# A change to a kernel

A Trainium2 kernel in raw Bass. Each change is traced through the code before it is run; then its result is given, and at the end why.

## The inputs

The reference program's inputs, by name, type and shape:

~~~text
L0_attn_a_x: float32 [1, 2048, 128]
L0_attn_a_Wq: float32 [128, 128]
L0_attn_a_Wk: float32 [128, 128]
L0_attn_a_Wv: float32 [128, 128]
L0_attn_b_Wq: float32 [128, 128]
L0_attn_b_bq: float32 [128]
L0_attn_b_Wk: float32 [128, 128]
L0_attn_b_bk: float32 [128]
L0_attn_b_Wv: float32 [128, 128]
L0_attn_b_bv: float32 [128]
L0_attn_b_Wp: float32 [128, 128]
L0_attn_b_bp: float32 [128]
L0_ffn_Wr: float32 [128, 8]
L0_ffn_br: float32 [8]
L0_ffn_W1: float32 [8, 128, 512]
L0_ffn_b1: float32 [8, 512]
L0_ffn_W2: float32 [8, 512, 128]
L0_ffn_b2: float32 [8, 128]
L1_attn_a_in_proj_w: float32 [512, 128]
L1_attn_a_conv_w: float32 [256, 1, 4]
L1_attn_a_conv_b: float32 [256]
L1_attn_a_x_proj_w: float32 [64, 256]
L1_attn_a_dt_proj_w: float32 [256, 64]
L1_attn_a_dt_proj_b: float32 [256]
L1_attn_a_A_log: float32 [256]
L1_attn_a_D: float32 [256]
L1_attn_a_out_proj_w: float32 [128, 256]
L1_attn_b_W_DQ: float32 [128, 32]
L1_attn_b_b_DQ: float32 [32]
L1_attn_b_W_UQ: float32 [32, 1024]
L1_attn_b_b_UQ: float32 [1024]
L1_attn_b_W_DKV: float32 [128, 32]
L1_attn_b_b_DKV: float32 [32]
L1_attn_b_W_UK: float32 [32, 1024]
L1_attn_b_b_UK: float32 [1024]
L1_attn_b_W_UV: float32 [32, 1024]
L1_attn_b_b_UV: float32 [1024]
L1_attn_b_W_QR: float32 [32, 256]
L1_attn_b_b_QR: float32 [256]
L1_attn_b_W_KR: float32 [128, 32]
L1_attn_b_b_KR: float32 [32]
L1_attn_b_W_O: float32 [1024, 128]
L1_attn_b_b_O: float32 [128]
L1_ffn_kernel: float32 [128, 128]
L1_ffn_bias: float32 [128]
L1_ffn_a: float32 [128, 16]
L1_ffn_b: float32 [16, 128]
L2_attn_a_W_in: float32 [128, 512]
L2_attn_a_conv_w: float32 [256, 1, 3]
L2_attn_a_conv_b: float32 [256]
L2_attn_a_W_B: float32 [256, 16]
L2_attn_a_W_C: float32 [256, 16]
L2_attn_a_A: float32 [16]
L2_attn_a_D: float32 [256]
L2_attn_a_W_out: float32 [256, 128]
L2_attn_b_wq: float32 [16, 128, 8]
L2_attn_b_bq: float32 [16, 1, 8]
L2_attn_b_wk: float32 [16, 128, 8]
L2_attn_b_bk: float32 [16, 1, 8]
L2_attn_b_wv: float32 [16, 128, 8]
L2_attn_b_bv: float32 [16, 1, 8]
L2_attn_b_wo: float32 [128, 128]
L2_attn_b_bo: float32 [128]
L2_ffn_wi: float32 [512, 128]
L2_ffn_bi: float32 [512]
L2_ffn_wo: float32 [128, 512]
L2_ffn_bo: float32 [128]
L2_ffn_lora_A: float32 [8, 16, 128]
L2_ffn_lora_B: float32 [8, 512, 16]
L2_ffn_gate_w: float32 [8, 128]
L2_ffn_gate_b: float32 [8]
L3_attn_a_Wq: float32 [128, 128]
L3_attn_a_Wk: float32 [128, 128]
L3_attn_a_Wv: float32 [128, 128]
L3_attn_a_Wkl: float32 [128, 128]
L3_attn_a_Wvl: float32 [128, 128]
L3_attn_a_haar_Wk: float32 [4, 8, 8]
L3_attn_a_haar_Wv: float32 [4, 8, 8]
L3_attn_a_haar_scale: float32 [4]
L3_attn_a_Wg: float32 [128, 256]
L3_attn_a_bg: float32 [128]
L3_attn_a_Wgo: float32 [1, 128]
L3_attn_a_bgo: float32 [1]
L3_attn_a_Wo: float32 [128, 128]
L3_attn_a_bo: float32 [128]
L3_attn_b_w_qkv: float32 [128, 384]
L3_attn_b_w_out: float32 [128, 128]
L3_attn_b_b_out: float32 [128]
L3_attn_b_mask_logits: float32 [5]
L3_ffn_gate_w: float32 [128, 8]
L3_ffn_gate_b: float32 [8]
L3_ffn_w1: float32 [8, 128, 512]
L3_ffn_b1: float32 [8, 512]
L3_ffn_w2: float32 [8, 512, 128]
L3_ffn_b2: float32 [8, 128]
~~~

## The kernel

This version passes the check below. Parts that the changes do not touch are left out, as marked.

~~~python
from contextlib import ExitStack
import numpy as np
import concourse.bass as bass
from concourse import mybir
F32 = mybir.dt.float32
BF16 = mybir.dt.bfloat16
ACT = mybir.ActivationFunctionType
ALU = mybir.AluOpType
AX = mybir.AxisListType
P = 128
T = 2048
D = 128
NT = T // P
CW = 512
NC = T // CW
TPC = CW // P
# ... lines 17 to 39 left out
    def sb(self, name, shape, dt=F32):
        return self.stack.enter_context(self.nc.sbuf_tensor(f"{self.name}_{name}", shape, dt))
# ... lines 42 to 47 left out
    def __init__(self, rows, rest, jobs, Vt, Wv, bv=None, turned=None, task=None):
        self.rows, self.rest, self.jobs, self.turned, self.Vt, self.Wv, self.bv, self.task = rows, rest, jobs, turned, Vt, Wv, bv, task
def residual_and_norm(g, pairs=None, bias=None, routed=False, first=False, jobs=(), jobs_ready=None, tables_in=None, heads=None, router=None, tokens=None):
# ... lines 51 to 53 left out
    with Stage(g, "norm") as st:
# ... lines 55 to 61 left out
        XB = 2 if tokens is None else NC
# ... lines 63 to 108 left out
        def first_part(act, n):
            if heads.turned is not None:
                act.wait_ge(turned, n + 1)
                act.activation(part(0, n), of(heads.rest, n), ACT.Identity).then_inc(first_done, 1)
# ... lines 113 to 116 left out
        def less_first(dve, n):
            dve.wait_ge(first_done, n + 1)
            rest = of(heads.rest, n)
            if heads.turned is not None:
                dve.tensor_tensor(rest, rest, part(0, n), ALU.subtract).then_inc(first_less, 1)
# ... lines 122 to 128 left out
        def second_part(act, n):
            act.wait_ge(on_dve if heads.turned is None else first_less, n + 1)
            act.activation(part(1, n), of(heads.rest, n), ACT.Identity).then_inc(second_done, 1)
        def less_second(dve, n):
            dve.wait_ge(second_done, n + 1)
            rest = of(heads.rest, n)
            dve.tensor_tensor(rest, rest, part(1, n), ALU.subtract).then_inc(second_less, 1)
# ... lines 136 to 139 left out
        with nc.Block() as block:
# ... lines 141 to 300 left out
            def _(pool):
# ... lines 302 to 312 left out
                def turn(n):
                    pool.wait_ge(on_dve, 2 * n + 2)
                    pool.tensor_tensor(of(heads.rest, n), of(heads.rest, n), of(heads.turned, n), ALU.add).then_inc(turned, 1)
                def third_part(n):
                    pool.wait_ge(second_less, n + 1)
                    pool.tensor_copy(part(2, n), of(heads.rest, n)).then_inc(third_done, 1)
# ... lines 319 to 495 left out
E_N = 8
# ... lines 497 to 499 left out
def split3(ch, dve, parts, value, rest):
    ch.link(dve.tensor_copy(parts[0], value))
    ch.link(dve.tensor_tensor(rest, value, parts[0], ALU.subtract))
    ch.link(dve.tensor_copy(parts[1], rest))
    ch.link(dve.tensor_tensor(rest, rest, parts[1], ALU.subtract))
    ch.link(dve.tensor_copy(parts[2], rest))
# ... lines 506 to 526 left out
    rows = 19
# ... lines 528 to 577 left out
    at = result_rows(n)
# ... lines 579 to 584 left out
def routed_experts(g, probability, name, b2):
    nc, W, v, X = g.nc, g.W, g.logits, g.X
    tokens, results = g.scratch["tokens"], g.scratch["results"]
    S, PICKS = SLOT_TILES, 2 * NT
    QUARTERS, PARTS = 4, 3
    PQ = PICKS // QUARTERS
    WB, XB, YB, AHEAD = 3, 10, 12, 8
# ... lines 592 to 595 left out
    with Stage(g, "routed") as st:
# ... lines 597 to 608 left out
        both = st.sb("both", [P, E_N, NT], BF16)
        upto, first = st.sb("upto", [P, E_N, NT]), st.sb("first", [P, E_N, NT])
# ... lines 611 to 616 left out
        place = st.sb("place", [P, 2, PICKS])
# ... lines 618 to 653 left out
        with nc.Block() as block:
# ... lines 655 to 804 left out
            def _(dve):
# ... lines 806 to 827 left out
                dve.tensor_tensor(in_tile[:], W["slot_tiles"].unsqueeze(1).to_broadcast([P, PICKS, S]),
                                  place[:, 0, :].unsqueeze(2).to_broadcast([P, PICKS, S]), ALU.is_equal).then_inc(in_tile_ready, 1)
                for q in range(QUARTERS):
# ... lines 831 to 834 left out
                    dve.tensor_tensor(lane[:, n, :], W["lanes"].unsqueeze(1).to_broadcast([P, PQ, P]),
                                      place[:, 1, n].unsqueeze(2).to_broadcast([P, PQ, P]), ALU.is_equal).then_inc(lane_ready, 1)
# ... lines 837 to 869 left out
                if not probability:
                    dve.wait_ge(gates_made, 2)
                    dve.tensor_reduce(gates[:], gate_table[:, 0:PARTS * S].rearrange("p (a s) -> p s a", s=S), AX.X, ALU.add).then_inc(gates_ready, 1)
# ... lines 873 to 902 left out
SETS = 3
ROW = DH + 1
SCALE = 1.0 / float(np.sqrt(DH))
def exp_steps(causal):
    if causal:
        which = [[(j, c, c) for c in range(NC)] for j in range(4)]
        which += [[(4 + i, 1, 1), (4 + i, 2, 2), (4 + i, 3, 3), (12 + i, 3, 4)] for i in range(4)]
        which += [[(8 + i, 2, 2), (8 + i, 3, 3), (9 + i, 2, 5), (9 + i, 3, 4)] for i in (0, 2)]
    else:
        which = [[(j, c, c) for c in range(NC)] for j in range(NT)]
# ... lines 913 to 915 left out
        for j, c, place in tiles:
# ... lines 917 to 922 left out
def max_units(causal):
# ... lines 924 to 926 left out
    whole = [(8 + n, 0, 1024, False) for n in range(8)]
    pairs = [(whole[4 + n], diagonal[(0, 8, 1, 9)[n]]) for n in range(4)]
    pairs += [(diagonal[low + at], diagonal[9 - low + at]) for low in (2, 3, 4) for at in (0, 8)]
    units = []
    while len(units) < 24:
        if len(units) in SINGLES:
# ... lines 933 to 939 left out
class HeadRows:
# ... lines 941 to 950 left out
        self.FILLED = 16 * sets
# ... lines 952 to 963 left out
    def copy_keys(self, eng, a):
        for i, b in enumerate(self.places[1]):
            if a == b:
                eng.dma_start(self.ks[0][DH * i:DH * (i + 1), :], self.k[a][0:DH, :]).then_inc(self.rows_in[0], 16)
# ... lines 968 to 985 left out
    n, at = 3 - a, (0, 3, 5)[a] * DH
# ... lines 987 to 989 left out
    n, at = 3 - a, (0, 3, 5)[a] * DH
# ... lines 991 to 994 left out
    rows = slice(h * DH, (h + 1) * DH)
# ... lines 996 to 1003 left out
def head_loop(g, Vt, attnT, rows, causal):
    nc = g.nc
    groups, S = exp_steps(causal)
# ... lines 1007 to 1009 left out
    units = max_units(causal)
    U = len(units)
    SB, PS = 3, 12
    AHEAD = 7 if causal else 8
# ... lines 1014 to 1025 left out
    with Stage(g, "heads") as st:
# ... lines 1027 to 1038 left out
        m, mrest = st.sb("m", [P, NT]), st.sb("mrest", [P, NT])
        mparts = st.sb("mparts", [P, 3, NT], BF16)
        mT = [st.sb(f"mT{i}", [3 * NT, P], BF16) for i in range(2)]
        m_in = [st.sem(f"m_in{i}") for i in range(SETS)]
# ... lines 1043 to 1062 left out
        with nc.Block() as block:
# ... lines 1064 to 1077 left out
            def _(sp):
# ... lines 1079 to 1090 left out
                def put_maxima(sp, h):
                    sp.wait_ge(ex_done, turned(h) + 1)
                    sp.dma_start(qs[h % SETS][TWICE:SUM_ROWS, :], mT[h % 2][:]).then_inc(m_in[h % SETS], 16)
# ... lines 1094 to 1099 left out
                sp.wait_ge(rows.filled, rows.FILLED)
# ... lines 1101 to 1123 left out
            def _(pe):
                def max_pass(xs):
# ... lines 1126 to 1140 left out
                    for x in xs:
                        _i, _half, w, diag = units[x % U]
                        if diag:
                            pe.matmul(mps[x % 2][:, w - P:w], g.ident_bf[:], g.mask_q[:], start=False, stop=True).then_inc(mx_ready, 1)
                def turn_max(h):
# ... lines 1146 to 1149 left out
                    pe.transpose(sps[e % SB][:, 0:P // 2].bitcast(BF16)[0:3 * NT, :], mparts[:].rearrange("p a t -> p (a t)"),
                                 g.ident_bf[:]).then_inc(sc_ready, 1)
                def scores(h, n, j, c, off, _place):
                    e = entry(h, n)
                    if n == 0:
                        pe.wait_ge(m_in[h % SETS], m_there(h))
# ... lines 1156 to 1161 left out
                    for low in range(0, P if diag else 0, QUAD):
                        ins = pe.matmul(sps[e % SB][low:low + QUAD, 0:P], g.ident_bf[:, low:low + QUAD], g.mask_k[:], start=False, stop=True,
                                        tile_position=(0, low))
                    ins.then_inc(sc_ready, 1)
                def product(h, s):
# ... lines 1167 to 1174 left out
                    for n, j, c, off, place in groups[s]:
                        row = 32 * (c if place < NC else place - NC)
                        p = pslot[(h * S + n) % PS][:, 0:CW - off]
                        if causal and (s == 0 or place >= NC):
# ... lines 1179 to 1186 left out
                while x < U + FIRST // 2:
# ... lines 1188 to 1190 left out
                while x < U + FIRST:
# ... lines 1192 to 1194 left out
                for h in range(HEADS):
                    for s, group in enumerate(groups):
                        for tile_of in group:
                            n = tile_of[0]
                            scores(h, *tile_of)
                            while x < due(h, n):
                                both = causal and x % U not in SINGLES
# ... lines 1202 to 1207 left out
                        late.append((h * S + group[-1][0], (h, s)))
                for _n, which in late:
                    product(*which)
                pe.wait_ge(inverted, 1)
                pe.wait_ge(spread_in, 16)
                pe.wait_ge(mx_taken, HEADS * U)
# ... lines 1214 to 1217 left out
            def _(act):
                def copy_max(h):
                    e = turned(h)
                    act.wait_ge(sc_ready, e + 1)
                    if h >= 2:
                        act.wait_ge(m_in[(h - 2) % SETS], m_there(h - 2))
                    act.activation(mT[h % 2][:], sps[e % SB][:, 0:P // 2].bitcast(BF16)[0:3 * NT, :], ACT.Identity).then_inc(ex_done, 1)
# ... lines 1225 to 1236 left out
                act.dma_start(qs[0][TWICE:SUM_ROWS, :], mT[0][:]).then_inc(m_in[0], 16)
# ... lines 1238 to 1253 left out
            def _(dve):
                def join_max(h):
                    dve.wait_ge(mx_taken, U * (h + 1))
# ... lines 1257 to 1265 left out
                for x in range(HEADS * U):
                    h, u = divmod(x, U)
                    i, half, w, _d = units[u]
# ... lines 1269 to 1294 left out
        rows = HeadRows(mem.enter_context(Stage(g, "head_rows")), SETS, TWICE, g.minus[0:3, :], True)
# ... lines 1296 to 1301 left out
        head_loop(g, Vt, attnT, rows, causal=False)
# ... lines 1303 to 1307 left out
        rows = HeadRows(mem.enter_context(Stage(g, "head_rows")), SETS, TWICE, g.minus[0:3, :], True)
# ... lines 1309 to 1326 left out
        head_loop(g, Vt, attnT, rows, causal=True)
# ... lines 1328 to 1333 left out
        rows = HeadRows(mem.enter_context(Stage(g, "head_rows")), SETS, TWICE, g.minus[0:3, :], True)
# ... lines 1335 to 1373 left out
        head_loop(g, Vt, attnT, rows, causal=False)
# ... lines 1375 to 1400 left out
        both = st.sb("both", [P, 2, DI])
# ... lines 1402 to 1729 left out
def lora_experts(g):
    nc, nT, yT, W, ready = g.nc, g.nT, g.yT, g.W, g.loaded["L2f"]
    BANKS, UNITS = 4, NC * NF
    with ExitStack() as stages:
# ... lines 1734 to 1737 left out
        st = stages.enter_context(Stage(g, "lora"))
# ... lines 1739 to 1748 left out
        with nc.Block() as block:
            @block.tensor
            def _(pe):
# ... lines 1752 to 1767 left out
                def first(u):
# ... lines 1769 to 1789 left out
                for u in range(UNITS):
# ... lines 1791 to 1794 left out
                    first(u)
# ... lines 1796 to 1807 left out
            def _(act):
# ... lines 1809 to 1811 left out
                def relu(u, which, there, done):
# ... lines 1813 to 1816 left out
                    act.activation(hr[which][u % 2][:], hps[u % BANKS][:], ACT.Relu, bias=W["L2f_bi"][:, f:f + 1]).then_inc(done, 1)
# ... lines 1818 to 1826 left out
            def _(dve):
                out = Chain(dve, o_ready)
                def masked(c, which):
                    dve.wait_ge(e_ready, 2 * c + which + 1)
                    dve.tensor_tensor(am[which][:, chunk(c)], aT[:, chunk(c)], eps[:], ALU.mult).then_inc(am_ready, 1)
# ... lines 1832 to 1851 left out
MLA_H, DC, DK = 8, 32, 128
MLA_SCALE = 1.0 / float(np.sqrt(DK + DC))
KC = 2 * DC
TRIPLE = 3 * DC
def latent_attention(g):
    nc, W, ready, nT = g.nc, g.W, g.loaded["L1b"], g.nT
    with Stage(g, "mla_mem") as mem:
        keys = mem.sb("keys", [P, T])
# ... lines 1860 to 1865 left out
        with Stage(g, "mla_loop_mem") as lm:
# ... lines 1867 to 1870 left out
            q_side = [lm.sb(f"q_side{i}", [P, CW], BF16) for i in range(2)]
            minus = lm.sb("minus", [P, P], BF16)
            residual_and_norm(g, *g.pending, jobs=[Job(keys, [(W["L1b_Wk2"], nT)], W["L1b_bk2"]),
                                                   Job(cq, [(W["L1b_Wq"], nT)], W["L1b_bq"])], jobs_ready=ready)
            with Stage(g, "mla_prep") as st:
                vps = st.ps("vps", [P, NT, DC])
                gps = st.ps("gps", [P, MLA_H, DC + 1])
# ... lines 1878 to 1883 left out
                def copies(rows, source):
                    return [(maps[rows, :, :].rearrange("p h (r a) -> p h r a", r=4), source[:, :, 0:DC].unsqueeze(2).to_broadcast([DC, MLA_H, 4, DC])),
                            (tilt[rows, :], source[:, :, DC])]
                with nc.Block() as block:
                    @block.tensor
                    def _(pe):
                        uq, uk, uv, wo = (W[f"L1b_{n}"].rearrange("p (h j) -> p h j", h=MLA_H) for n in ("UQ1T", "UKT", "UVT", "WO"))
                        for h in range(MLA_H):
                            for low in (0, KC):
                                ins = pe.matmul(gps[low:low + DC, h, :], uk[:, h, :], uq[:, h, :], start=True, stop=True, tile_position=(0, low))
                        ins.then_inc(g_ready, 1)
                        for i in range(NT):
                            ins = pe.matmul(vps[:, i, :], nT[:, tile(i)], W["L1b_Wk"][:, 0:DC], start=True, stop=True)
# ... lines 1897 to 1905 left out
                    def _(pool):
                        pool.memset(minus[:], -1.0).then_inc(cleared, 1)
                        for t in q_side:
                            pool.memset(t[:], 0.0).then_inc(cleared, 1)
                        pool.wait_ge(cleared, 3)
                        for c in range(NC):
                            r = slice(DC * c, DC * (c + 1))
                            pool.tensor_copy(queries[r, :], cq[r, chunk(c)]).then_inc(copied, 1)
                    @block.vector
                    def _(dve):
# ... lines 1916 to 1919 left out
                        dve.memset(Vt[:, :, DC:2 * DC], 1.0)
                        dve.memset(rough_q[TRIPLE:TRIPLE + 3, :], 1.0)
                        dve.wait_ge(g_ready, 1)
                        for low in (0, KC):
                            for out, value in copies(slice(low, low + DC), gps[low:low + DC, :, :]):
# ... lines 1925 to 1930 left out
                        dve.tensor_tensor(Vt[:, :, 0:DC], vps[:], W["L1b_bkv"].unsqueeze(1).to_broadcast([P, NT, DC]), ALU.add)
# ... lines 1932 to 1938 left out
                    def _(act):
                        for low in (DC, KC + DC):
                            for out, value in copies(slice(low, low + DC), rope[low:low + DC]):
# ... lines 1942 to 1951 left out
            latent_head_loop(g, kh, queries, rough_q, q_side, minus, keys, maps, tilt, Vt, pc)
        residual_and_norm(g, [(pc[0], Bm[:, 0, :]), (pc[1], Bm[:, 1, :])], ybias[:])
def latent_head_loop(g, kh, queries, rough_q, q_side, minus, keys, maps, tilt, Vt, pc):
    nc = g.nc
    S = NT * 2
    U = NT * 2
    RING = 3
    SLOTS = 6
# ... lines 1960 to 1965 stand in the diff
    DIRECT = 12
    ADDS = DIRECT - 1
    PARTS = 3 * NT
    LASTH = MLA_H - 1
    K_ROWS = TRIPLE + 3
    with Stage(g, "latent_heads") as st:
        ring = [st.ps(f"ring{i}", [P, 2 * CW]) for i in range(RING)]
        ops = st.ps("ops", [P, CW])
        misc = st.ps("misc", [P, CW])
        tps = misc[:, 0:P // 2].bitcast(BF16)
        tilt_rows = misc[:].bitcast(BF16)
        rough_k = [st.sb(f"rough_k{i}", [P, T], BF16) for i in range(2)]
        tiltT = st.sb("tiltT", [PARTS, MLA_H, P], BF16)
# ... lines 1979 to 1981 left out
        STAGED = 2 * (MLA_H - KEPT)
# ... lines 1983 to 1987 left out
        kh_in = [st.sem(f"kh_in{i}") for i in range(3)]
        tilt_rest = pslot[0][:, 0:P].rearrange("p (h t) -> p h t", h=MLA_H)
        tilt_parts = pslot[1][:].bitcast(BF16)[:, 0:MLA_H * PARTS].rearrange("p (h a t) -> p h a t", h=MLA_H, a=3)
# ... lines 1991 to 1997 stand in the diff
        (k_ready, k_copied, k_rounded, k_rest, sc_ready, ex_done, pv_done, z_done, mx_ready, mx_taken, m_split,
         m_turned, m_copied, o_copied, o_out, dve_done, dve_cleared) = (st.sem(n) for n in (
             "k_ready", "k_copied", "k_rounded", "k_rest", "sc_ready", "ex_done", "pv_done", "z_done",
             "mx_ready", "mx_taken", "m_split", "m_turned", "m_copied", "o_copied", "o_out", "dve_done", "dve_cleared"))
        tilt_ready, tilt_split_done, tilt_split, tilt_turned, tilt_scaled, tilt_copied = (st.sem(n) for n in (
            "tilt_ready", "tilt_split_done", "tilt_split", "tilt_turned", "tilt_scaled", "tilt_copied"))
# ... lines 2004 to 2006 left out
        def rows_of(h):
            return pc[h // 4][DC * (h % 4):DC * (h % 4 + 1), :]
        def slot(p, h):
            return pslot[(S * h + p) % SLOTS]
        def sums_done(h):
            return (added_last, 0) if h == LASTH else (added, ADDS * h)
        def taken(eng, p, h):
            if p // 2 < DIRECT:
# ... lines 2015 to 2035 stand in the diff
            return ring[home[place[which]]]
        def bank(which, x):
# ... lines 2038 to 2044 stand in the diff
            if previous[place[which]] is not None:
                pe.wait_ge(*freed[previous[place[which]]])
        def half_of(pair):
            return slice(2 * CW * pair, 2 * CW * (pair + 1))
        def add_pair(eng, h, j, x):
            done, base = sums_done(h)
            eng.wait_ge(ex_done, S * h + 2 * j + x + 1)
            if j > 1:
                eng.wait_ge(done[x], base + j - 1)
            so_far = slot(x, h)[:] if j == 1 else psum[h % 2][:, x, :]
            eng.tensor_tensor(psum[h % 2][:, x, :], so_far, slot(2 * j + x, h)[:], ALU.add).then_inc(done[x], 1)
        with nc.Block() as block:
            @block.sync
            def _(sp):
                def store(sp, h):
                    sp.wait_ge(o_divided, h + 1)
                    for c in range(NC if h + 1 < MLA_H else 2):
# ... lines 2062 to 2074 stand in the diff
                    h, at = KEPT + i // 2, half_of(i % 2)
                    sp.wait_ge(staged_made, 2 * i + 2)
                    sp.dma_start(g.scratch["latent_keys"][h][:, at], staged[i % 4][0:DC, :]).then_inc(staged_out[i % 4], 16)
                    sp.wait_ge(staged_rest, i + 1)
                    sp.dma_start(g.scratch["latent_rough"][h][:, at], staged_rough[i % 4][0:TRIPLE, :]).then_inc(staged_rough_out[i % 4], 16)
# ... lines 2080 to 2088 stand in the diff
                        for i in range(4):
                            sp.wait_ge(staged_rough_out[i], 16 * STAGED // 4)
                    if h + 2 < MLA_H:
                        sp.wait_ge(sc_ready, 2 * S * h + 1)
# ... lines 2093 to 2100 left out
            def _(pool):
                for i in range(STAGED):
                    low = staged_rough[i % 4][DC:KC, :]
                    pool.wait_ge(staged_made, 2 * i + 2)
                    pool.tensor_tensor(low, staged[i % 4][DC:KC, :], low, ALU.subtract).then_inc(staged_rest, 1)
                for i in range(4):
                    pool.wait_ge(staged_rough_out[i], 16 * STAGED // 4)
                for h in range(LASTH):
# ... lines 2109 to 2114 left out
            def _(pe):
                def make_keys(h, pair):
                    wait_for_banks(pe, ("keys", h, pair))
                    for x in range(2):
                        half = slice(KC * x, KC * (x + 1))
                        pe.matmul(bank(("keys", h, pair), x), maps[half, h, :], keys[half, chunk(2 * pair + x)], start=True, stop=True).then_inc(k_ready, 1)
                def max_pair(h, u):
                    i, pair = u % NT, u // NT
                    if i == 0:
                        if h < KEPT:
                            pe.wait_ge(k_rest, 2 * h + pair + 1)
# ... lines 2126 to 2128 left out
                    for x in range(2):
                        ins = pe.matmul(bank(("max", h, u), x), rough_q[0:K_ROWS, tile(i)], rough_k[h % 2][0:K_ROWS, chunk(2 * pair + x)],
                                        start=True, stop=True)
                    ins.then_inc(mx_ready, 1)
                def turn_max(h):
# ... lines 2134 to 2143 stand in the diff
                            pe.wait_ge(kh_in[h % 3], 16 * NC * (h // 3 + (0 if h % 3 < KEPT else 1)))
                    wait_for_banks(pe, ("score", h, p))
                    for x in range(2):
                        c = 2 * (p % 2) + x
                        r = slice(DC * c, DC * (c + 1))
                        pe.matmul(bank(("score", h, p), x), kh[h % 3][r, tile(p // 2)], queries[r, :], start=True, stop=False,
                                  tile_position=(DC * c, 0))
                    for x in range(2):
                        c = 2 * (p % 2) + x
                        r = slice(DC * c, DC * (c + 1))
                        pe.matmul(bank(("score", h, p), x), minus[r, :], q_side[h % 2][r, :], start=False, stop=True,
                                  tile_position=(DC * c, 0)).then_inc(sc_ready, 1)
                def product(h, j):
# ... lines 2157 to 2165 left out
                    if j >= DIRECT:
                        for c in range(NC):
                            pe.matmul(misc[DC * c:DC * (c + 1), :], Vt[:, 0, DC:2 * DC], at[c], start=(j == DIRECT), stop=False,
                                      tile_position=(0, DC * c))
                    for c in range(NC):
                        ins = pe.matmul(ops[DC * c:DC * (c + 1), :], Vt[:, j, 0:DC], at[c], start=(j == 0), stop=(j == NT - 1),
                                        tile_position=(0, DC * c))
                    ins.then_inc(pv_done, 1)
                def denominators(h):
                    done, base = sums_done(h)
                    for x in range(2):
                        pe.wait_ge(done[x], base + ADDS)
                    for c in range(NC):
                        ins = pe.matmul(misc[DC * c:DC * (c + 1), :], Vt[:, 0, DC:2 * DC],
# ... lines 2180 to 2190 stand in the diff
                ins.then_inc(tilt_turned, 1)
                for u in range(2):
                    max_pair(0, u)
                for pair in range(2):
                    make_keys(1, pair)
                for u in range(2, U):
# ... lines 2197 to 2207 stand in the diff
                    for p in range(S):
                        scores(h, p)
                        if p % 2:
                            for unit in maxima_at(h, p - 1):
# ... lines 2212 to 2219 left out
                            denominators(h - 1)
                        if h + 1 < MLA_H and p == TURNED:
                            turn_max(h + 1)
                product(LASTH, NT - 1)
# ... lines 2224 to 2233 stand in the diff
                    act.wait_ge(k_ready, 2 * (2 * KEPT + i + 1))
                    if i == 0:
                        act.wait_ge(tilt_split, 1)
                    if i >= 4:
                        act.wait_ge(staged_rough_out[i % 4], 16 * (i // 4))
                    act.activation(staged_rough[i % 4][0:TRIPLE, :], source[0:TRIPLE, :], ACT.Identity).then_inc(staged_made, 1)
                    if i >= 4:
                        act.wait_ge(staged_out[i % 4], 16 * (i // 4))
                    act.activation(staged[i % 4][0:KC, :], source[0:KC, :], ACT.Identity).then_inc(staged_made, 1)
# ... lines 2243 to 2262 stand in the diff
                act.wait_ge(tilt_scaled, 1)
                for h in range(MLA_H):
                    for p in range(S):
                        n = S * h + p
# ... lines 2267 to 2281 left out
                take_product(LASTH)
                act.wait_ge(o_divided, MLA_H)
                for c in range(2, NC):
                    act.dma_start(rows_of(LASTH)[:, chunk(c)], osb[DC * c:DC * (c + 1), :]).then_inc(o_late, 16)
                act.wait_ge(o_late, 32)
            @block.vector
            def _(dve):
                LINKS = 6
                def split_tilt():
                    dve.wait_ge(tilt_ready, 1)
                    value = ops[:, 0:MLA_H * NT].rearrange("p (t h) -> p h t", h=MLA_H)
                    ch = Chain(dve, tilt_split_done)
                    split3(ch, dve, [tilt_parts[:, :, a, :] for a in range(3)], value, tilt_rest)
                    dve.nop().then_inc(tilt_split, 1)
# ... lines 2296 to 2302 stand in the diff
                    dve.tensor_reduce(mx[:, u % NT, u // NT:u // NT + 1], pair_of(("max", h, u))[:], AX.X, ALU.max).then_inc(mx_taken, 1)
                def split_max(h):
# ... lines 2305 to 2311 stand in the diff
                    at = misc[:, piece * CW // 4:(piece + 1) * CW // 4]
                    dve.reciprocal(at, at).then_inc(o_inverted, 1)
                def divide(h):
# ... lines 2315 to 2317 left out
                dve.memset(mparts[:], 0.0).then_inc(dve_cleared, 1)
                split_tilt()
                for pair in range(2):
                    rest_of_keys(0, pair)
                dve.wait_ge(dve_cleared, 1)
                for u in range(2):
                    maximum(0, u)
                for pair in range(2):
# ... lines 2326 to 2334 stand in the diff
                        if p % 2:
                            for q in (p - 1, p):
                                for unit in maxima_at(h, q):
                                    maximum(*unit)
                                    if unit[1] == U - 1:
                                        split_max(unit[0])
                        if h == LASTH and LAG <= p < 2 * DIRECT + LAG and (p - LAG) // 2:
# ... lines 2342 to 2349 left out
                for piece in range(4):
                    invert(LASTH, piece)
                divide(LASTH)
# ... lines 2353 to 2363 left out
NINE_IN = 16 * 4
LOCAL_SETS = 5
DIRECT = 2
DIRECT_IN = 16 * 6
LOCAL_FILLED = 4
def local_head_loop(g, Vt, attnT, rows_of):
# ... lines 2370 to 2372 left out
    LEAD, LAG = 8, 2
    def rows_there(h):
        first = DIRECT_IN if h % LOCAL_SETS < DIRECT else NINE_IN + (16 if h % LOCAL_SETS == LOCAL_FILLED else 0)
        return first + NINE_IN * (h // LOCAL_SETS)
    def m_there(h):
        return 16 * (h // LOCAL_SETS + 1)
    def due(n):
        return min(N, n + 1 + G + LEAD, G + 2 + 2 * (n + 1))
    TURN_AT = {2: 1, 4: 2}
    TURN_AT.update({G * h - 5: h for h in range(3, HEADS)})
    with Stage(g, "local_heads") as st:
# ... lines 2384 to 2395 left out
        mrest = st.sb("mrest", [P, NT])
        mparts = st.sb("mparts", [P, 3, NT], BF16)
        mT = [st.sb(f"mT{i}", [3 * NT, P], BF16) for i in range(2)]
        m_in = [st.sem(f"m_in{i}") for i in range(LOCAL_SETS)]
        o_out, o_more = [st.sem(f"o_out{i}") for i in range(2)], [st.sem(f"o_more{i}") for i in range(2)]
        (dve_cleared, sc_ready, ex_done, pv_done, mx_ready, mx_taken, m_split, m_turned, m_copied, o_copied, spread_in,
         inverted, spread_done, joined, v_shifted) = (st.sem(n) for n in (
             "dve_cleared", "sc_ready", "ex_done", "pv_done", "mx_ready", "mx_taken", "m_split", "m_turned",
# ... lines 2404 to 2412 left out
        with nc.Block() as block:
            @block.gpsimd
            def _(pool):
# ... lines 2416 to 2418 left out
                def split(h):
                    pool.wait_ge(mx_taken, G * (h + 1))
                    if h:
                        pool.wait_ge(m_turned, h)
                    split3(ch, pool, [mparts[:, a, :] for a in range(3)], m[h % 2][:], mrest[:])
# ... lines 2424 to 2432 left out
            def _(sp):
                def load(sp, h):
                    load_nine(g, sp, h, qs[h % LOCAL_SETS], ks[h % LOCAL_SETS], rows_in[h % LOCAL_SETS])
                def put_maxima(sp, h):
                    sp.wait_ge(m_copied, h + 1)
                    sp.dma_start(qs[h % LOCAL_SETS][PAIRS * DH:PAIRS * DH + 3, :], mT[h % 2][:]).then_inc(m_in[h % LOCAL_SETS], 16)
# ... lines 2439 to 2441 left out
                sp.wait_ge(rows_of.filled, rows_of.FILLED)
# ... lines 2443 to 2466 left out
            def _(pe):
                def max_group(n):
# ... lines 2469 to 2475 left out
                    for low in range(0, P, STRIP):
                        pe.matmul(bank[low:low + STRIP, 0:TPC * NEAR], g.ident_bf[:, low:low + STRIP], seen[:], start=True, stop=False,
# ... lines 2478 to 2485 left out
                def turn_max(h):
# ... lines 2487 to 2489 left out
                    pe.transpose(turned[:], mparts[:].rearrange("p a t -> p (a t)"), g.ident_bf[:]).then_inc(m_turned, 1)
                def scores(n):
                    h, x = divmod(n, G)
                    q, k = qs[h % LOCAL_SETS][0:PAIRS * DH + 3, :], ks[h % LOCAL_SETS][0:PAIRS * DH + 3, :]
                    if x == 0:
                        pe.wait_ge(m_in[h % LOCAL_SETS], m_there(h))
# ... lines 2496 to 2498 left out
                    for low in range(0, P, STRIP):
                        pe.matmul(s[low:low + STRIP, :], g.ident_bf[:, low:low + STRIP], seen[:], start=True, stop=False, tile_position=(0, low))
# ... lines 2501 to 2543 left out
            def _(act):
                def copy_max(h):
                    act.wait_ge(m_turned, h + 1)
                    if h >= 2:
                        act.wait_ge(m_in[(h - 2) % LOCAL_SETS], m_there(h - 2))
                    act.activation(mT[h % 2][:], turned[:], ACT.Identity).then_inc(m_copied, 1)
# ... lines 2550 to 2557 left out
                act.dma_start(qs[0][PAIRS * DH:PAIRS * DH + 3, :], mT[0][:]).then_inc(m_in[0], 16)
# ... lines 2559 to 2603 left out
RING = 5
# ... lines 2605 to 2670 left out
def linear_levels(g, qp, qtok, ntok, Wc, tri, means, own_head, fixed_in, glob):
    nc, nT = g.nc, g.nT
    with Stage(g, "linear") as st:
        tps = [st.ps(f"tps{i}", [P, 2 * CW]) for i in range(2)]
# ... lines 2675 to 2681 left out
        ktok = [st.sb(f"ktok{i}", [P, 2, P]) for i in range(RING)]
        v1 = [st.sb(f"v1_{i}", [P, 2, VH + HEADS]) for i in range(RING)]
# ... lines 2684 to 2697 left out
        LEAD = 6
        def carried(n):
            return (NT - 1) * (n // NT) + n % NT
        def of(ring, n):
            return ring[(n // 2) % RING][:, n % 2, :]
        with nc.Block() as block:
            @block.tensor
            def _(pe):
# ... lines 2706 to 2726 left out
                def prefix(n):
# ... lines 2728 to 2730 left out
                    for x in range(2):
                        ins = pe.matmul(tps[n % 2][:, chunk(x)], tri, prod[n % 3][:, chunk(x)], start=True, stop=True)
# ... lines 2733 to 2749 left out
                for p in range(LEAD // 2):
# ... lines 2751 to 2753 left out
                for n in range(STEPS):
# ... lines 2755 to 2759 left out
                    if n % 2 == 0 and n + LEAD < STEPS:
                        keys_values((n + LEAD) // 2)
                    if n % TPC == 1 and NT <= n + LEAD + 1 < STEPS:
                        mean_group((n + LEAD + 1) // TPC)
# ... lines 2764 to 2768 left out
            def _(act):
                def key_halves(p):
# ... lines 2771 to 2776 left out
                    if p >= RING:
                        act.wait_ge(den_ready, 2 * (p - RING) + 2)
                        act.wait_ge(state_summed, carried(2 * (p - RING) + 1) + (0 if (2 * (p - RING) + 1) % NT == NT - 1 else 1))
                    act.activation(v1[p % RING][:, :, 0:VH], kvps[:, :, P:2 * P], ACT.Identity).then_inc(v_ready, 1)
# ... lines 2781 to 2797 left out
                act.wait_ge(ones_set, RING)
                for p in range(LEAD // 2):
                    key_halves(p)
                for n in range(STEPS):
                    if n >= 2 and (n - 2) % NT:
                        copy_earlier(n - 2)
                    if n % 2 == 0 and n + LEAD < STEPS:
                        key_halves((n + LEAD) // 2)
                    if n % TPC == 1 and NT <= n + LEAD + 1 < STEPS:
                        copy_mean((n + LEAD + 1) // TPC)
# ... lines 2808 to 2810 left out
            def _(dve):
                def queries(n):
                    return qtok[:, tile(n % NT)].rearrange("p (h d) -> p h d", d=DH)
                def times_queries(n):
# ... lines 2815 to 2817 left out
                    dve.tensor_tensor(terms[n % 4][:, 0:VH, 0:DH].rearrange("p (e h) d -> p e h d", h=HEADS),
                                      tps[n % 2][:].rearrange("p (e h d) -> p e h d", h=HEADS, d=DH),
# ... lines 2820 to 2859 left out
            def _(pool):
                def keys(p):
                    pool.wait_ge(rounded, 2 * p + 2)
                    pool.wait_ge(r_ready, p + 1)
                    if p >= RING:
                        pool.wait_ge(den_ready, 2 * (p - RING) + 2)
                        pool.wait_ge(state_summed, carried(2 * (p - RING) + 1) + (0 if (2 * (p - RING) + 1) % NT == NT - 1 else 1))
                    pool.tensor_tensor(ktok[p % RING][:], e[p % 2][:], r[p % 2][:], ALU.add).then_inc(k_ready, 1)
# ... lines 2868 to 2893 left out
                pool.wait_ge(ones_set, RING)
                for p in range(2):
                    keys(p)
                for n in range(STEPS):
                    products(n)
                    if n % 2 and n + 3 < STEPS:
                        keys((n + 3) // 2)
# ... lines 2901 to 2991 left out
SCRATCH = [("latent_keys", (MLA_H, DC, T), F32), ("latent_rough", (MLA_H, 3 * DC, T), BF16), ("q_parts", (5, P, T), BF16), ("k_parts", (3, P, T), BF16),
           ("tokens", (T, D), F32), ("results", (2 * T + SLOT_TILES * P, D), F32)]
def layout(a):
    groups = {}
    def put(group, name, rows):
        rows = np.asarray(rows)
        groups.setdefault(group, []).append((name, rows.reshape(rows.shape[0], -1)))
# ... lines 2999 to 3081 left out
    rope = np.concatenate([b["W_QR"], b["b_QR"][None]]).reshape(DC + 1, MLA_H, DC).transpose(2, 1, 0).reshape(DC, MLA_H * (DC + 1))
# ... lines 3083 to 3091 left out
    for level in range(LEVELS):
        for n in ("haar_Wk", "haar_Wv"):
# ... lines 3094 to 3096 left out
            haar.append(full[:, by_column] if n == "haar_Wv" else full)
# ... lines 3098 to 3128 left out
def hale_fixed():
    s, t = np.arange(P)[:, None], np.arange(P)[None, :]
    parts = [(s <= t) * 1.0]
    for level in range(LEVELS):
        size = 2 ** (level + 1)
        parts.append(np.where((s <= t) & (s // size == t // size), (np.float32(1.0) / (t % size + 1).astype(np.float32)), 0.0))
# ... lines 3135 to 3162 left out
def shape_constants():
# ... lines 3164 to 3181 left out
    pair = np.zeros((3 * P, 32))
# ... lines 3183 to 3196 left out
        def sb(name, shape, dt=F32):
            return ctx.enter_context(nc.sbuf_tensor(name, shape, dt))
# ... lines 3199 to 3213 left out
        at = 0
        for name, rows, cols in const_cols:
# ... lines 3216 to 3221 left out
        g.ident_bf = sb("ident_bf", [P, P], BF16)
# ... lines 3223 to 3251 left out
                    dve.tensor_copy(t[0:32, :], g.W["pair"][:, i * P:(i + 1) * P])
# ... lines 3253 to 3298 left out
        at = 0
        for _, rows in members:
# ... lines 3301 to 3306 left out
    at, const_cols = 0, []
# ... lines 3308 to 3319 left out
~~~

## The check

Each version is built for the chip and then run in the instruction-level simulator with its race detector on. The run must end, and the outputs must be finite and agree with the reference within bounds. A version can fail by a data race, a semaphore race, a deadlock, NaN or inf, wrong values, a read of memory that it has not written, or a refusal by the build. The simulator fills memory that was never written with NaN and refuses most reads of bytes that still belong to an earlier tile. The race detector takes semaphore waits and drains, with what follows from them, as order. Queue order serves between TensorE's matmuls and transposes, except in the row-tile case below; on another engine it does not order a compute instruction's write after an earlier compute instruction's read, whatever the distance. It also counts as data races, when nothing orders them, two engines on one PSUM bank and 32-partition quadrant, reads included; two matmuls from different row tiles of one tiling mode into one bank and quadrant; and two Pool instructions in which different Q7 cores both read or both write the same 16 partitions, the cores being counted from each operand's start partition. A wait on an engine's compute instruction covers its earlier compute instructions. Most reads of SBUF or PSUM bytes last written under another tensor's name are refused, padding included.

## Change 1, to the kernel above

~~~diff
--- before.py
+++ after.py
@@ -1960,6 +1960,8 @@
     AHEAD = 10
     SUMS = 9
     KEPT = 2
+    LEAD = 4
+    FILLED = (AHEAD - LEAD)
     TURNED = 25
     LAG = 3
     INVERT = (11, 12, 13, 14)
@@ -1991,7 +1993,7 @@
         osb = st.sb("osb", [P, CW])
         mx = st.sb("mx", [P, NT, 2])
         m, mrest = misc[:, P:P + NT], misc[:, P + NT:P + 2 * NT]
-        mparts = st.sb("mparts", [P, P // NT, NT], BF16)
+        mparts = st.sb("mparts", [P, P], BF16)
         mT = [st.sb(f"mT{i}", [P, P], BF16) for i in range(2)]
         m_in = [st.sem(f"m_in{i}") for i in range(2)]
         tilt_in = [st.sem(f"tilt_in{i}") for i in range(2)]
@@ -2015,21 +2017,36 @@
                 done, base = sums_done(h)
                 eng.wait_ge(done[p % 2], base + max(1, p // 2))
         def maxima_at(h, p):
-            v = h * U + p + AHEAD
-            return [(1 + v // U, v % U)] if v < U * LASTH else []
+            j = p // 2
+            if h == 0 and j < FILLED:
+                vs = [LEAD + 3 * j] if p % 2 == 0 else [LEAD + 3 * j + 1, LEAD + 3 * j + 2]
+            else:
+                vs = [h * U + p + AHEAD]
+            return [(1 + v // U, v % U) for v in vs if v < U * LASTH]
         STAGE_AT = {4 + 2 * i: i for i in range(STAGED)}
-        passes = [("keys", 0, 0), ("keys", 0, 1)] + [("max", 0, u) for u in range(2)] + [("keys", 1, 0), ("keys", 1, 1)]
-        for u in range(2, U):
-            passes += [("keys", KEPT + STAGE_AT[u] // 2, STAGE_AT[u] % 2)] if u in STAGE_AT else []
+        passes = [("keys", 0, 0), ("keys", 0, 1)] + [("max", 0, u) for u in range(2)] + [("keys", 1, 0), ("keys", 1, 1)] + [("max", 0, u) for u in (2, 3)]
+        home = [n % RING for n in range(len(passes))]
+        for u in range(4, U):
+            if u in STAGE_AT:
+                passes.append(("keys", KEPT + STAGE_AT[u] // 2, STAGE_AT[u] % 2))
+                home.append((STAGE_AT[u] + 2) % RING)
             passes.append(("max", 0, u))
-        passes += [("max", 1, u) for u in range(AHEAD)]
-        home = [n % RING for n in range(len(passes))]
+            home.append((home[-1] + 1) % RING)
+        for u in range(LEAD):
+            passes.append(("max", 1, u))
+            home.append((home[-1] + 1) % RING)
+        named = {home[-3]: 0, home[-2]: 2, home[-1]: 1}
+        home = [named[n] for n in home]
+        first = 0
         for h in range(MLA_H):
             for j in range(NT):
                 units = maxima_at(h, 2 * j) + maxima_at(h, 2 * j + 1)
                 passes += [("score", h, 2 * j), ("score", h, 2 * j + 1)] + [("max", *unit) for unit in units]
-                first = j % 2
-                home += [first, 2, 1 - first, first] if units else [(2 * j) % RING, (2 * j + 1) % RING]
+                if units:
+                    home += [first, 2] + [1 - first, first, 1 - first][:len(units)]
+                    first = first if len(units) == 3 else 1 - first
+                else:
+                    home += [(2 * j) % RING, (2 * j + 1) % RING]
         place = {which: n for n, which in enumerate(passes)}
         previous = [max((m for m in range(n) if home[m] == home[n]), default=None) for n in range(len(passes))]
         def pair_of(which):
@@ -2038,7 +2055,7 @@
             return pair_of(which)[:, x * CW:(x + 1) * CW]
         freed = {place["score", h, p]: (ex_done, S * h + p + 1) for h in range(MLA_H) for p in range(S)}
         freed.update({place["max", h, u]: (mx_taken, U * h + u + 1) for h in range(MLA_H) for u in range(U)})
-        freed.update({place["keys", h, x]: (k_rest, 2 * h + x + 1) for h in range(KEPT) for x in range(2)})
+        freed.update({place["keys", h, x]: (k_copied, 2 * h + x + 1) for h in range(KEPT) for x in range(2)})
         freed.update({place["keys", KEPT + i // 2, i % 2]: (staged_made, 2 * i + 2) for i in range(STAGED)})
         assert sorted(freed) == list(range(len(passes)))
         def wait_for_banks(pe, which):
@@ -2062,13 +2079,13 @@
                         q = DC * c
                         sp.dma_start(rows_of(h)[:, chunk(c)], osb[q:q + DC, :]).then_inc(o_out, 16)
                 def load_tilt(h):
+                    sp.wait_ge(tilt_copied, 1 if h < 2 else 2)
                     sp.dma_start(rough_k[h % 2][TRIPLE:K_ROWS, :], tiltT[:, h, :]).then_inc(tilt_in[h % 2], 16)
                 def load_keys(h):
                     for c in range(NC):
                         sp.dma_start(kh[h % 3][DC * c:DC * (c + 1), :], g.scratch["latent_keys"][h]).then_inc(kh_in[h % 3], 16)
                 def load_rough(h):
                     sp.dma_start(rough_k[h % 2][0:TRIPLE, :], g.scratch["latent_rough"][h]).then_inc(tilt_in[h % 2], 16)
-                sp.wait_ge(tilt_copied, 1)
                 load_tilt(0)
                 load_tilt(1)
                 for i in range(STAGED):
@@ -2080,9 +2097,7 @@
                 for h in range(MLA_H):
                     sp.wait_ge(m_copied, h + 1)
                     for c in range(NC):
-                        for a in range(3):
-                            at = a * NT + TPC * c
-                            sp.dma_start(q_side[h % 2][DC * c + a:DC * c + a + 1, :], mT[h % 2][at:at + TPC, :]).then_inc(m_in[h % 2], 16)
+                        sp.dma_start(q_side[h % 2][DC * c:DC * c + 3, :], mT[h % 2][3 * TPC * c:3 * TPC * (c + 1), :]).then_inc(m_in[h % 2], 16)
                     if h == 0:
                         for i in range(4):
                             sp.wait_ge(staged_out[i], 16 * STAGED // 4)
@@ -2134,10 +2149,10 @@
                     pe.wait_ge(m_split, h + 1)
                     if h >= 2:
                         pe.wait_ge(o_divided, h - 1)
-                    pe.transpose(tps, mparts[:].rearrange("p a t -> p (a t)"), g.ident_bf[:]).then_inc(m_turned, 1)
+                    pe.transpose(tps, mparts[:], g.ident_bf[:]).then_inc(m_turned, 1)
                 def scores(h, p):
                     if p == 0:
-                        pe.wait_ge(m_in[h % 2], 16 * 3 * NC * (h // 2 + 1))
+                        pe.wait_ge(m_in[h % 2], 16 * NC * (h // 2 + 1))
                         if h < KEPT:
                             pe.wait_ge(k_copied, 2 * h + 2)
                         else:
@@ -2180,11 +2195,11 @@
                                         psum[h % 2][:, c // 2, (c % 2) * CW:(c % 2 + 1) * CW],
                                         start=False, stop=True, tile_position=(0, DC * c))
                     ins.then_inc(z_done, 1)
-                for pair in range(2):
-                    make_keys(0, pair)
                 for t in range(NT):
                     ins = pe.matmul(ops[:, 8 * t:8 * (t + 1)], keys[0:KC, tile(t)], tilt[0:KC, :], start=True, stop=True)
                 ins.then_inc(tilt_ready, 1)
+                for pair in range(2):
+                    make_keys(0, pair)
                 pe.wait_ge(tilt_split, 1)
                 for h in range(MLA_H):
                     ins = pe.transpose(tilt_rows[0:PARTS, h * P:(h + 1) * P], tilt_parts[:, h].rearrange("p a t -> p (a t)"), g.ident_bf[:])
@@ -2197,11 +2212,11 @@
                     if u in STAGE_AT:
                         make_keys(KEPT + STAGE_AT[u] // 2, STAGE_AT[u] % 2)
                     max_pair(0, u)
-                for u in range(AHEAD // 2):
+                for u in range(2):
                     max_pair(1, u)
-                pe.wait_ge(tilt_copied, 1)
+                pe.wait_ge(tilt_copied, 2)
                 turn_max(0)
-                for u in range(AHEAD // 2, AHEAD):
+                for u in range(2, LEAD):
                     max_pair(1, u)
                 pe.wait_ge(tilt_scaled, 1)
                 for h in range(MLA_H):
@@ -2224,10 +2239,13 @@
                 denominators(LASTH)
             @block.scalar
             def _(act):
-                def take_keys(h, pair):
+                def round_keys(h, pair):
                     at, n = half_of(pair), 2 * h + pair + 1
                     act.wait_ge(k_ready, 2 * n)
                     act.activation(rough_k[h % 2][0:TRIPLE, at], pair_of(("keys", h, pair))[0:TRIPLE, :], ACT.Identity).then_inc(k_rounded, 1)
+                def copy_keys(h, pair):
+                    at = half_of(pair)
+                    act.wait_ge(k_rest, 2 * h + pair + 1)
                     act.activation(kh[h % 3][:, at], pair_of(("keys", h, pair))[:], ACT.Identity).then_inc(k_copied, 1)
                 def stage_keys(i):
                     source = pair_of(("keys", KEPT + i // 2, i % 2))
@@ -2243,20 +2261,26 @@
                 def copy_max(h):
                     act.wait_ge(m_turned, h + 1)
                     if h >= 2:
-                        act.wait_ge(m_in[h % 2], 16 * 3 * NC * (h // 2))
+                        act.wait_ge(m_in[h % 2], 16 * NC * (h // 2))
                     act.activation(mT[h % 2][:], tps, ACT.Identity).then_inc(m_copied, 1)
                 def take_product(h):
                     act.wait_ge(pv_done, NT * (h + 1))
                     if h:
                         act.wait_ge(o_out, 16 * NC * h)
                     act.activation(osb[:], ops[:], ACT.Identity).then_inc(o_copied, 1)
-                for pair in range(2):
-                    take_keys(0, pair)
+                round_keys(0, 0)
+                round_keys(0, 1)
+                rows = tilt_rows[0:PARTS, :].rearrange("p (h q) -> p h q", q=P)
                 act.wait_ge(tilt_turned, 1)
-                act.activation(tiltT[:], tilt_rows[0:PARTS, :].rearrange("p (h q) -> p h q", q=P), ACT.Identity).then_inc(tilt_copied, 1)
+                act.activation(tiltT[:, 0:2, :], rows[:, 0:2, :], ACT.Identity).then_inc(tilt_copied, 1)
+                copy_keys(0, 0)
+                copy_keys(0, 1)
+                act.activation(tiltT[:, 2:MLA_H, :], rows[:, 2:MLA_H, :], ACT.Identity).then_inc(tilt_copied, 1)
                 act.activation(tilt_bias[:], ops[:, 0:MLA_H * NT].rearrange("p (t h) -> p h t", h=MLA_H), ACT.Identity, scale=MLA_SCALE).then_inc(tilt_scaled, 1)
                 for pair in range(2):
-                    take_keys(1, pair)
+                    round_keys(1, pair)
+                for pair in range(2):
+                    copy_keys(1, pair)
                 for i in range(STAGED):
                     stage_keys(i)
                 copy_max(0)
@@ -2296,7 +2320,6 @@
                 def rest_of_keys(h, pair):
                     dve.wait_ge(k_rounded, 2 * h + pair + 1)
                     low = rough_k[h % 2][DC:KC, half_of(pair)]
-                    dve.wait_ge(k_copied, 2 * h + pair + 1)
                     dve.tensor_tensor(low, pair_of(("keys", h, pair))[DC:KC, :], low, ALU.subtract).then_inc(k_rest, 1)
                 def maximum(h, u):
                     dve.wait_ge(mx_ready, U * h + u + 1)
@@ -2305,7 +2328,9 @@
                     dve.wait_ge(mx_taken, U * (h + 1))
                     ch = Chain(dve, dve_done, base=LINKS * h)
                     ch.link(dve.tensor_reduce(m, mx[:], AX.X, ALU.max))
-                    split3(ch, dve, [mparts[:, a, :] for a in range(3)], m, mrest)
+                    by_chunk = mparts[:, 0:PARTS].rearrange("p (c a t) -> p c a t", c=NC, a=3)
+                    whole, rest = (at.rearrange("p (c t) -> p c t", c=NC) for at in (m, mrest))
+                    split3(ch, dve, [by_chunk[:, :, a, :] for a in range(3)], whole, rest)
                     assert ch.n == LINKS
                     dve.nop().then_inc(m_split, 1)
                 def invert(h, piece):
@@ -2326,9 +2351,9 @@
                     rest_of_keys(1, pair)
                 for u in range(2, U):
                     maximum(0, u)
-                dve.wait_ge(tilt_copied, 1)
+                dve.wait_ge(tilt_copied, 2)
                 split_max(0)
-                for u in range(AHEAD):
+                for u in range(LEAD):
                     maximum(1, u)
                 for h in range(MLA_H):
                     for p in range(S):
~~~

### Trace

1. Hunks in order.
- a. Constants LEAD = 4 and FILLED = 6 are added.
- b. `mparts` becomes [P, P] bf16, the same 256 bytes.
- c. `maxima_at` gives three units per j for h = 0, j < 6; `passes` and `home` (PSUM `ring` slots) are rebuilt.
- d. `freed` for kept keys moves from k_rest to k_copied.
- e. SP: the `tilt_copied` wait moves into `load_tilt`; `q_side` loads drop from 12 DMAs to 4 (m_in).
- f. PE: transpose of `mparts[:]`, m_in count 16·NC; tilt matmuls precede `make_keys(0, ·)`; the lead-in has 4 units; `tilt_copied` wait is 2.
- g. ACT: `take_keys` splits into `round_keys` and `copy_keys` (waits k_rest); the `tiltT` copy splits in two.
- h. DVE: `rest_of_keys` drops its k_copied wait; `split3` writes a (c a t) layout; `tilt_copied` wait is 2.

2. Max units of head 1. Lead-in covers v = 0..3. For j = 0..5: 4 | 5,6; 7 | 8,9; ... 19 | 20,21. At j = 6, p = 12 gives 12 + 10 = 22. Every unit appears once, ascending, so `mx_ready` and `mx_taken` counts U·h + u + 1 hold.

3. Prologue homes. STAGED = 12, STAGE_AT keys are 4, 6, ..., 26. Before renaming: keys00 0, keys01 1, max0 2, max1 0, keys10 1, keys11 2, max2 0, max3 1. Then i = 0: keys 2, max4 0, max5 1; i = 1: keys 0, max6 1, max7 2; i = 2: keys 1, max8 2, max9 0; i = 3: keys 2 again. For i = 11: keys 13 % 3 = 1, max26 2, max27 0, max28 1, max29 2, max30 0, max31 1; head 1 units: 2, 0, 1, 2. `named` = {0: 0, 1: 2, 2: 1}, a bijection, so sharing is unchanged. The `passes` order matches the PE order: keys0, max0, max1, keys1, max2, max3, keys/max.

4. Does ACT still exclude DVE on a keys bank? `round_keys` reads [0:96]; `rest_of_keys` waits k_rounded ≥ n and reads [32:64]; `copy_keys` waits k_rest ≥ n and reads all partitions; PE reuse waits k_copied. The chain round, rest, copy, overwrite is complete for each pair. The Trainium skill, "PSUM — Partial Sum Buffer", counts two readers on one bank and quadrant as a collision, and this chain keeps them apart.

5. Is there a cycle in the prologue? PE: tilt matmuls, keys00, keys01, wait tilt_split, transposes, max0. DVE: `split_tilt` needs only tilt_ready, then rest00 and rest01 need k_rounded 1, 2. ACT: round00, round01, wait tilt_turned, first `tiltT` copy, copy00, copy01. max0 needs k_rest 1 and a fresh slot; any tilt_in wait (lines left out) is fed by `load_tilt(0)`, which needs tilt_copied 1, independent of max0. max1 needs k_copied 1; keys10 needs k_copied 2; keys11 needs mx_taken 1. ACT round10, round11 need k_ready 6, 8. PE max2 follows max1 on its slot (mx_taken 2), max3 follows keys10 (k_copied 3), staged keys i = 0 follows keys11 (k_copied 4). DVE rest10, rest11 come before maximum(0, 2), so copy10 and copy11 proceed. No cycle.

6. Staging. keys i = 1 sits on the slot of max4, max6 on max5's, max7 on keys i = 0's (staged_made 2). `stage_keys(i)` waits k_ready 2(4 + i + 1), matching 8 prior increments. For i ≥ 4 it waits on SP stores, which SP issues after `load_tilt(0)`, `load_tilt(1)`; both need only tilt_copied 1. This runs through.

7. Main-loop homes, j = 0, first = 0: score0 0, score1 2, units 1, 0, 1. PE order printed: `scores(h, p)`, and at odd p the units of p − 1; where the units of p are issued is in lines 2212 to 2219, left out. If they follow directly, the order equals `passes`. If they come after the next even score, unit 5 (slot 0) would be issued after score2 (slot 0), whose previous is unit 5. In the passing code the homes were [first, 2, 1 − first, first] with the next score on 1 − first; now the next score sits on `first`, shared with the middle unit. The passing `passes` list names both units directly after the odd score, and the printed lines give no other order.

8. With that order: score2 waits mx_taken for unit 5, score3 waits ex_done 2, unit 7 waits for unit 6, unit 8 for ex_done 3. DVE takes units at odd p in the order (p − 1, p), ascending. At j = 6, first = 0: homes 0, 2, 1, 0, then first = 1. h = 1 starts after 10 flips at 0, equal to the old j % 2. Every reuse has a wait on `previous`.

9. `tilt_copied` now has two increments, both on ACT and in its FIFO order. A wait for 1 is met by the first copy (heads 0, 1), which is what `load_tilt(0)` and `load_tilt(1)` read; heads ≥ 2 wait for 2. Both copies read `misc` after tilt_turned and write disjoint columns. PE `turn_max(0)` and DVE `split_max(0)` write `misc` only after 2. No semaphore race.

10. `ops` bank. DVE reads it in `split_tilt`; ACT reads it for `tilt_bias` after tilt_turned, which follows PE's tilt_split wait. That increment rides on a nop, which is no completion signal by itself; the order depends on `Chain.link`, left out, and the hunk does not alter it. Moving `make_keys` touches only `ring` banks, and removes no printed wait.

11. `rough_k` and `kh`. round writes rows 0:96, rest rewrites 32:64 after k_rounded, tilt DMA writes 96:99. `max_pair` waits k_rest; `scores` waits k_copied 2h + 2. `load_tilt` for later heads keeps its surrounding waits.

12. Layout. `by_chunk[:, c, a, t]` is column 12c + 4a + t, with m column 4c + t; shapes are [P, 4, 4] on both sides. Columns 48..127 hold the memset zeros. After the transpose, `mT` rows 12c..12c+11 are (a, t). The DMA moves [12, 128] bf16 into [3, 512]: 1536 elements each, row a receiving t = 0..3 in order, as before. Partitions step only in dim 0 on both sides. The earlier form paired [4, 128] with [1, 512]; whether the builder pairs 12 rows with 3 is not printed, and the Trainium skill does not say. m_in gains 64 per head: scores wait 64(h//2 + 1), `copy_max` 64(h//2), both full counts.

13. Values. Head 1's max split still falls at p = 21 (v = 31), before TURNED = 25. During j < 6, extra units read `rough_k[1]` pair 1 from u = 16, guarded by k_rest 4.

14. Weighing. No step reaches a certain fault. The riskiest new access is `copy_keys` reading a keys bank after DVE, closed by `act.wait_ge(k_rest, 2 * h + pair + 1)` and the k_copied entry in `freed`. Remaining risks are a build refusal of the 12-to-3 row DMA and the unseen PE unit order. The forecast is a pass.

Verdict before the run: it passes the check (chance of passing: 70 in 100).

### Result

The version passed the check. It also gave the right result on a Trainium2 chip.

## Why change 1 passed

A near version failed with a data race:

~~~text
PsumBankConflict: PSUM bank conflict (core 0): Activation READ(21_latent_heads_ring0) and the earlier DVE READ(21_latent_heads_ring0) both use PSUM bank 0, partitions 32-63, and nothing orders them: the earlier instruction is DVE instruction #1365 and engine Activation is only synchronized with DVE instructions through #1364.
Prior Instruction I-24088 : DVE TensorTensor wait:S[21_latent_heads_k_rounded]>=1 out=[dt.bfloat16@21_latent_heads_rough_k0_set+65536:[[2048, 32], [1, 1024]]] in=[dt.float32@21_latent_heads_ring0_set+32768:[[1024, 32], [1, 1024]], dt.bfloat16@21_latent_heads_rough_k0_set+65536:[[2048, 32], [1, 1024]]] op=AluOpType.subtract  update:S[21_latent_heads_k_rest]++1
[cut]
~~~

From that version to this one:

~~~diff
--- before.py
+++ after.py
@@ -2056,13 +2056,10 @@
         freed = {place["score", h, p]: (ex_done, S * h + p + 1) for h in range(MLA_H) for p in range(S)}
         freed.update({place["max", h, u]: (mx_taken, U * h + u + 1) for h in range(MLA_H) for u in range(U)})
-        freed.update({place["keys", h, x]: (k_rest, 2 * h + x + 1) for h in range(KEPT) for x in range(2)})
+        freed.update({place["keys", h, x]: (k_copied, 2 * h + x + 1) for h in range(KEPT) for x in range(2)})
         freed.update({place["keys", KEPT + i // 2, i % 2]: (staged_made, 2 * i + 2) for i in range(STAGED)})
         assert sorted(freed) == list(range(len(passes)))
         def wait_for_banks(pe, which):
-            old = previous[place[which]]
-            if old is not None:
-                pe.wait_ge(*freed[old])
-                if passes[old][0] == "keys" and passes[old][1] < KEPT:
-                    pe.wait_ge(k_copied, 2 * passes[old][1] + passes[old][2] + 1)
+            if previous[place[which]] is not None:
+                pe.wait_ge(*freed[previous[place[which]]])
         def half_of(pair):
             return slice(2 * CW * pair, 2 * CW * (pair + 1))
@@ -2249,4 +2246,5 @@
                 def copy_keys(h, pair):
                     at = half_of(pair)
+                    act.wait_ge(k_rest, 2 * h + pair + 1)
                     act.activation(kh[h % 3][:, at], pair_of(("keys", h, pair))[:], ACT.Identity).then_inc(k_copied, 1)
                 def stage_keys(i):
@@ -2282,4 +2280,5 @@
                 for pair in range(2):
                     round_keys(1, pair)
+                for pair in range(2):
                     copy_keys(1, pair)
                 for i in range(STAGED):
~~~

The riskiest place is the keys slot in PSUM, `pair_of(("keys", h, pair))`, which ACT reads twice and DVE once. Before the change `dve.wait_ge(k_copied, 2 * h + pair + 1)` kept DVE behind both ACT reads. The change removes that wait and reverses the order, so `act.wait_ge(k_rest, 2 * h + pair + 1)` in `copy_keys` now holds ACT's full-partition read behind the subtract in `rest_of_keys`. The copy is then the last reader, so `freed` names `k_copied`, and that one wait covers all three reads before PE overwrites the slot.

The near version lacks the `k_rest` wait. Its message names the DVE side: I-24088, the subtract that waits `k_rounded>=1`, reads `ring0` on partitions 32-63 (`[DC:KC, :]`) and increments `k_rest`. The ACT instruction is cut, but the code leaves only `copy_keys(0, 0)`: keys (0, 0) has home 0 before and after `named`, `round_keys(0, 0)` precedes the subtract through `k_rounded`, and later ACT reads of `ring0` follow PE work issued after PE waited for `k_rest` 1. The near version's waits in `wait_for_banks` ordered only PE, not ACT against DVE.

The rule stands in the message and in the Trainium skill, "PSUM — Partial Sum Buffer": two engines on one bank and 32-partition quadrant collide, reads against reads included, and colliding readers on trn2 mostly get wrong data. The near version on a chip: not run.

The trace in hindsight. Step 4 decided it: it followed round, rest, copy and overwrite on the keys slot and closed on the `k_rest` wait and the `k_copied` entry; step 14 named that access as the riskiest. Steps 7 and 8 rested on the left-out PE order of the odd units, step 10 on `Chain.link`, steps 5 and 11 on left-out `tilt_in` waits, step 12 on the builder pairing 12 rows with 3. The pass settles the unit order (no deadlock) and the DMA: it built, and the chip gave the right result.

To carry over. When a wait between two engines that read one PSUM slot is removed or their order is reversed, check that a semaphore wait, new or already there, or a drain, with what follows from them, still separates the two reads on each shared bank and quadrant, and that the wait freeing the slot names the reader that is now last.
